# A change to a kernel

A Trainium2 kernel in raw Bass. Each change is traced through the code before it is run; then its result is given, and at the end why.

## The inputs

From the reference program:

~~~python
kernel_name = 'mk_decoder_postln_d1_seqx_r8_ba1f30'
~~~

The reference program's inputs, by name, type and shape:

~~~text
x: float32 [32, 64, 512]
ctx_4096: float32 [32, 64, 512]
L0_attn_q_codes: int32 [512, 4096]
L0_attn_q_scales: float32 [4, 4096]
L0_attn_k_codes: int32 [512, 1024]
L0_attn_k_scales: float32 [4, 1024]
L0_attn_v_codes: int32 [512, 1024]
L0_attn_v_scales: float32 [4, 1024]
L0_attn_o_codes: int32 [4096, 512]
L0_attn_o_scales: float32 [32, 512]
L0_ffn_Wg: float32 [1376, 512]
L0_ffn_Wu: float32 [1376, 512]
L0_ffn_Wd: float32 [512, 1376]
L0_ffn_ag: float32 [1376]
L0_ffn_au: float32 [1376]
L0_ffn_ad: float32 [512]
~~~

## The kernel

This version passes the check below. Parts that the changes do not touch are left out, as marked.

~~~python
import numpy as np
from contextlib import ExitStack
import concourse.bass as bass
from concourse import mybir
F32 = mybir.dt.float32
F16 = mybir.dt.float16
BF16 = mybir.dt.bfloat16
I32 = mybir.dt.int32
ALU = mybir.AluOpType
ACT = mybir.ActivationFunctionType
AX = mybir.AxisListType
P = 128
BATCH, SEQ, HID = 32, 64, 512
NH, NKV, HD = 32, 8, 128
REP = NH // NKV
TOK = BATCH * SEQ
TILES = TOK // P
KC = HID // P
QKV = (REP + 2) * HD
ROT = (REP + 1) * HD
GROUP_W = KC * QKV + REP * HID
CHUNK = 640
# ... lines 23 to 28 stand in the diff
FFN_W = 2 * KC * INTER + IC * HID
FCH = UNITS // STEP - TILES // STEP
WSCALE = 64.0
EPS = 1e-5
def in_range(n, lo, hi):
    return not isinstance(n, int) or lo <= n < hi
def last(end, step):
    return end - step + 1
def above(n, count):
    return not isinstance(n, int) or count > 0
def attention(nc, keep, x_nat, x_t, w_codes, w_scales, cos_d, sin_d, mask_d, ident_d, ffn_d):
    acc, xth, xtl, ffn_w, ident = keep["acc"], keep["xth"], keep["xtl"], keep["ffn_w"], keep["ident"]
    with ExitStack() as ctx:
        def sb(name, shape, dt):
            return ctx.enter_context(nc.sbuf_tensor(name, shape, dt))
        def pb(name, cols):
            return ctx.enter_context(nc.psum_tensor(name, [P, cols], F32))
        def sem(name):
            return ctx.enter_context(nc.semaphore(name))
        wh = sb("wh", [P, 2 * GROUP_W], F16)
        wl = sb("wl", [P, 2 * GROUP_W], F16)
        codes = sb("codes", [P, 2, CHUNK], I32)
# ... lines 51 to 57 stand in the diff
        mask = sb("mask", [P, REP * P], BF16)
        identb = sb("identb", [P, P], BF16)
# ... lines 60 to 77 left out
        ps_s = pb("ps_s", 512)
        ps_p = pb("ps_p", 512)
# ... lines 80 to 86 stand in the diff
        consts = sem("consts")
        xth_ready, xtl_ready = sem("xth_ready"), sem("xtl_ready")
        w32_ready, wh_ready, wl_ready = sem("w32_ready"), sem("wh_ready"), sem("wl_ready")
        ffn_ready = sem("ffn_ready")
# ... lines 91 to 99 left out
        acc_added = sem("acc_added")
# ... lines 101 to 106 left out
        def _(sp):
# ... lines 108 to 116 left out
            for dst, src in ((cos, cos_d), (sin, sin_d), (mask32, mask_d), (ident, ident_d)):
                sp.dma_start(dst[:], src).then_inc(const_in, 16)
            sp.dma_start(acc[:], x_nat.rearrange("t p f -> p t f")).then_inc(x_in, 16)
            with sp.Fori(2, last(NKV * NCHUNK, 2), 2) as c:
                load_chunk(c, 0)
# ... lines 122 to 131 stand in the diff
                        pool.wait_ge(ffn_ready, load_ffn)
                    pool.dma_start(ffn32[:], ffn_d[bass.ds(load_ffn, 1), :, :].rearrange("a p f -> p (a f)")
                                   ).then_inc(ffn_in, 16)
                if in_range(n, 1, UNITS + 1):
                    pool.wait_ge(inv_ready, n)
                    if above(n, n - 1):
                        pool.wait_ge(p_t, n - 1)
                    nc.gpsimd.tensor_tensor(
                        probn[:], prob[:],
                        inv[:, 1 - par, :].unsqueeze(2).to_broadcast([P, REP, P]),
                        ALU.mult).then_inc(prob_ready, 1)
                if in_range(n, 0, UNITS):
                    pool.wait_ge(rot_parts, 2 * n + 2)
                    if above(n, n):
                        pool.wait_ge(qk_t, n)
                    nc.gpsimd.tensor_tensor(rot[:], rot_c[:], rot_s[:], ALU.add).then_inc(rotated, 1)
# ... lines 148 to 154 stand in the diff
                body(n0, False)
            slot(UNITS, 0, None)
        @block.scalar
        def _(act):
            act.wait_ge(const_in, 64)
            nc.scalar.activation(identb[:], ident[:], ACT.Copy)
            nc.scalar.activation(mask[:].rearrange("p (h k) -> p h k", h=REP),
                                 mask32[:].unsqueeze(1).to_broadcast([P, REP, P]), ACT.Copy).then_inc(consts, 1)
            def chunk_high(c, buf):
# ... lines 164 to 175 stand in the diff
                    if above(n, n - 1):
                        act.wait_ge(prob_ready, n - 1)
# ... lines 178 to 195 left out
                if in_range(n, 1, UNITS + 1):
                    act.wait_ge(pv_done, n)
                    nc.scalar.activation(oth[:, 1 - par, :], ps_o[:], ACT.Copy).then_inc(oth_ready, 1)
# ... lines 199 to 212 stand in the diff
                body(n0, False)
            slot(UNITS, 0, None, 0)
        @block.vector
        def _(dve):
            def dequantise(c, buf):
                dve.wait_ge(chunk_in[buf], c // 2 * 32 + 32)
                if above(c, c - 1):
                    dve.wait_ge(wh_ready, c - 1)
                    dve.wait_ge(wl_ready, c - 1)
                nc.vector.scalar_tensor_tensor(w32[:, buf, :], codes[:, buf, :], -8.0, scales[:, buf, :],
                                               ALU.add, ALU.mult).then_inc(w32_ready, 1)
            def chunk_low(c, buf):
                dve.wait_ge(wh_ready, c + 1)
# ... lines 226 to 243 stand in the diff
                                            AX.X, ALU.max, negate=True).then_inc(max_ready, 1)
                if chunk is not None:
                    if above(n, n):
                        dve.wait_ge(qkv_done, n)
                    if above(n, n - 2):
                        dve.wait_ge(out_done, n - 2)
# ... lines 250 to 263 stand in the diff
                        dve.wait_ge(rotated, n)
                    nc.vector.tensor_tensor(rot_c[:], ps_qkv[:, 0:ROT], cos[:], ALU.mult).then_inc(rot_parts, 1)
                    src = ps_qkv[:, 0:ROT].rearrange("p (i two) -> p two i", two=2)
# ... lines 267 to 280 left out
                if in_range(n, 1, UNITS + 1):
                    dve.wait_ge(oth_ready, n)
                    nc.vector.tensor_tensor(otl[:, 1 - par, :], ps_o[:], oth[:, 1 - par, :],
                                            ALU.subtract).then_inc(otl_ready, 1)
                if in_range(n, 0, UNITS):
                    dve.wait_ge(qkh_ready, n + 1)
# ... lines 287 to 311 stand in the diff
                            xh = xth[:, k, bass.ds(xcol(n), P)]
                            xl = xtl[:, k, bass.ds(xcol(n), P)]
# ... lines 314 to 324 left out
                def project(h):
                    if not in_range(n, 2, UNITS + 2):
                        return
                    if h == 0:
                        pe.wait_ge(otl_ready, n - 1)
                        if above(n, n - 2):
                            pe.wait_ge(acc_added, n - 2)
                    w = bass.ds(wcol(n + 2 * TILES - 2, KC * QKV + h * HID), HID)
                    oh = oth[:, par, h * P:(h + 1) * P]
                    nc.tensor.matmul(ps_out[:], oh, wh[:, w], start=(h == 0), stop=False)
                    nc.tensor.matmul(ps_out[:], oh, wl[:, w], start=False, stop=False)
                    m = nc.tensor.matmul(ps_out[:], otl[:, par, h * P:(h + 1) * P], wh[:, w],
                                         start=False, stop=(h == REP - 1))
                    if h == REP - 1:
                        m.then_inc(out_done, 1)
# ... lines 340 to 360 left out
                if in_range(n, 0, UNITS):
# ... lines 362 to 374 left out
                                             stop=(h == REP - 1))
# ... lines 376 to 398 stand in the diff
        dve.wait_ge(sem_dve, n)
    v, root, r, a = (work[:, i, :] for i in range(4))
    step(nc.vector.reciprocal(r, root), count + 1)
    step(nc.vector.tensor_tensor(a, r, r, ALU.mult), count + 2)
    step(nc.vector.tensor_tensor(root, a, v, ALU.mult), count + 3)
    step(nc.vector.tensor_scalar(a, root, -0.5, 1.5, ALU.mult, ALU.add), count + 4)
    step(nc.vector.tensor_tensor(rstd[:], r, a, ALU.mult), count + 5)
    return count + 5
def normalise(nc, out, tile, meanvar, rstd, t):
    mean = meanvar[:, bass.ds(t, 1), 0:1].rearrange("p a f -> p (a f)")
    return nc.vector.tensor_scalar(out, tile, mean, rstd[:, bass.ds(t, 1)], ALU.subtract, ALU.mult)
def cross_attention(nc, keep, ctx_nat, ctx_t):
    acc, ident = keep["acc"], keep["ident"]
    SCALE = float(SEQ) ** -0.5
    VC = SEQ + 1
    FILLS = 7
    with ExitStack() as ctx:
        def sb(name, shape, dt):
            return ctx.enter_context(nc.sbuf_tensor(name, shape, dt))
        def pb(name, cols, dt=F32):
# ... lines 419 to 425 stand in the diff
        identh = sb("identh", [P, P], F16)
        ct32 = sb("ct32", [P, 2, TOK], F32)
        vth = sb("vth", [P, KC, BATCH, VC], F16)
        vtl = sb("vtl", [P, KC, BATCH, SEQ], F16)
        ctx32 = sb("ctx32", [P, 2, HID], F32)
        q_pair = sb("q_pair", [P, 4, HID], F16)
        k_pair = sb("k_pair", [P, 4, HID], F16)
        q_high = sb("q_high", [P, 4, HID], F16)
        k_low = sb("k_low", [P, 4, HID], F16)
# ... lines 435 to 446 left out
        stat = sem("stat1")
        root = sem("root1")
        ct_in = [sem("ct_in0"), sem("ct_in1")]
        vth_ready, vtl_ready = sem("vth_ready"), sem("vtl_ready")
# ... lines 451 to 454 left out
        high_ready, low_ready = sem("high_ready"), sem("low_ready")
# ... lines 456 to 458 left out
        pv_done, inv_ready, un_ready, un_t, x_added = (
            sem("pv_done1"), sem("inv_ready1"), sem("un_ready"), sem("un_t"), sem("x_added"))
        def mine(b):
            return slice(0, SEQ) if b % 2 == 0 else slice(SEQ, P)
        def other(b):
            return slice(SEQ, P) if b % 2 == 0 else slice(0, SEQ)
        block = ctx.enter_context(nc.Block())
        def run(eng, slot, first, end):
            for s in range(first, 4):
                slot(s, s % 4)
            with eng.Fori(4, last(BATCH - 4, 4), 4) as s0:
                for j in range(4):
                    slot(s0 + j, j)
            for s in range(BATCH - 4, end):
# ... lines 473 to 479 stand in the diff
            def load(t, buf):
                if above(t, 2 * t - 2):
                    sp.wait_ge(low_ready, 2 * t - 2)
                sp.dma_start(ctx32[:, buf, :], ctx_nat[bass.ds(t, 1), :, :].rearrange("a p f -> p (a f)")
# ... lines 484 to 489 stand in the diff
        @block.gpsimd
        def _(pool):
# ... lines 492 to 498 left out
            def slot(s, j):
                if in_range(s, 2, BATCH + 2):
                    for mc in range(KC):
                        pool.wait_ge(ph_ready, (s - 2) * KC + mc + 1)
                        nc.gpsimd.tensor_tensor(pl[:, j % 2, mc, :], e32[:, mc % 2, :], ph[:, j % 2, mc, :],
                                                ALU.subtract).then_inc(pl_ready, 1)
            run(pool, slot, 0, BATCH + 2)
# ... lines 506 to 536 stand in the diff
                        if above(c, c - 1):
                            act.wait_ge(pl_ready, c - 1)
                        nc.scalar.activation(e32[:, mc % 2, :], ps_e[mc % 2][:], ACT.Exp,
                                             scale=SCALE).then_inc(exp_ready, 1)
                        if mc == 0 and above(s, s - 3):
# ... lines 542 to 559 stand in the diff
            norm(0)
# ... lines 561 to 577 stand in the diff
                if in_range(s, 1, BATCH + 1):
                    dve.wait_ge(parts_t, s)
                    b1 = (j - 1) % 4
                    at = other(b1).start
# ... lines 582 to 584 left out
                for mc in range(KC):
                    if in_range(s, 0, BATCH):
# ... lines 587 to 594 stand in the diff
                        dve.wait_ge(parts_t, s - 1)
                    nc.vector.tensor_copy(negmax_parts[:, j % 2, :, 0], negmax[:, j % 2, :]).then_inc(parts_ready, 1)
                    dve.wait_ge(parts_ready, 2 * s + 1)
                    nc.vector.tensor_tensor(negmax_parts[:, j % 2, :, 1], negmax[:, j % 2, :],
                                            negmax_parts[:, j % 2, :, 0], ALU.subtract).then_inc(parts_ready, 1)
                if j % 2 == 1 and in_range(s, 5, BATCH + 5):
                    t = (s - 5) // 2
# ... lines 602 to 607 stand in the diff
                    v = ps_v[b3 % 2][:, 0:KC * VC].rearrange("p (n c) -> p n c", n=KC)
                    nc.vector.reciprocal(inv[:, b3 % 2, :], v[:, :, SEQ]).then_inc(inv_ready, 1)
                    dve.wait_ge(inv_ready, s - 2)
                    at = SEQ * (b3 % 2)
# ... lines 612 to 617 stand in the diff
            pe.wait_ge(fills, FILLS)
            pe.wait_ge(ident_ready, 1)
            def attend(s, j, n):
# ... lines 621 to 631 left out
                for mc in range(KC):
                    full, part = out[:, n * VC:(n + 1) * VC], out[:, n * VC:n * VC + SEQ]
                    high = vth[:, mc, bass.ds(s - 3, 1), :].rearrange("p a c -> p (a c)")
# ... lines 635 to 683 left out
                attend(s, j, 3)
# ... lines 685 to 692 stand in the diff
    with ExitStack() as ctx:
        def sb(name, shape, dt):
# ... lines 695 to 729 stand in the diff
                                 ).then_inc(small_in, 16)
# ... lines 731 to 752 stand in the diff
                    act.wait_ge(gu_done, u + 1)
                    nc.scalar.activation(gate[0:r, par, :], ps_g[par][0:r, :], ACT.Silu,
# ... lines 755 to 856 stand in the diff
        def sb(name, shape, dt):
            return ctx.enter_context(nc.sbuf_tensor(name, shape, dt))
        keep = {
            "acc": sb("acc", [P, TILES, HID], F32),
            "xth": sb("xth", [P, KC, TOK], F16),
# ... lines 862 to 867 stand in the diff
        feed_forward(nc, keep, ag_d, au_d, ad_d, out_d)
# ... lines 869 to 883 left out
    rows = o.reshape(NKV, REP, -1, HID).transpose(0, 2, 1, 3)
# ... lines 885 to 897 left out
def kernel(x, ctx_4096, L0_attn_q_codes, L0_attn_q_scales, L0_attn_k_codes, L0_attn_k_scales,
# ... lines 899 to 919 left out
    for name, v in host.items():
        v = np.ascontiguousarray(v)
        arrays[f"in_{name}"] = v
        args[name] = nc.dram_tensor(f"in_{name}", v.shape, mybir.dt.from_np(v.dtype), kind="ExternalInput").ap()
    args["out_d"] = nc.dram_tensor("out_0", (TILES, P, HID), F32, kind="ExternalOutput").ap()
# ... lines 925 to 927 left out
~~~

## The check

Each version is built for the chip and then run in the instruction-level simulator with its race detector on. The run must end, and the outputs must be finite and agree with the reference within bounds. A version can fail by a data race, a semaphore race, a deadlock, NaN or inf, wrong values, a read of memory that it has not written, or a refusal by the build. The simulator fills memory that was never written with NaN and refuses most reads of bytes that still belong to an earlier tile.

## Change 1, to the kernel above

~~~diff
--- before.py
+++ after.py
@@ -23,6 +23,7 @@
 NCHUNK = GROUP_W // CHUNK
 UNITS = NKV * TILES
 STEP = 4
+XB = STEP * P
 INTER = 1376
 IC = -(-INTER // P)
 ILAST = INTER - (IC - 1) * P
@@ -51,7 +52,7 @@
         scales = sb("scales", [P, 2, CHUNK], F32)
         w32 = sb("w32", [P, 2, CHUNK], F32)
         ffn32 = sb("ffn32", [P, CHUNK], F32)
-        xt32 = sb("xt32", [P, TOK], F32)
+        xt32 = sb("xt32", [P, 2, KC, XB], F32)
         cos = sb("cos", [P, ROT], F32)
         sin = sb("sin", [P, ROT], F32)
         mask32 = sb("mask32", [P, P], F32)
@@ -80,7 +81,7 @@
         ps_o = pb("ps_o", 512)
         ps_out = pb("ps_out", 512)
         const_in = sem("const_in")
-        xt_in = sem("xt_in")
+        xt_in = [sem("xt_in0"), sem("xt_in1")]
         x_in = sem("x_in")
         chunk_in = [sem("chunk_in0"), sem("chunk_in1")]
         ffn_in = sem("ffn_in")
@@ -122,10 +123,13 @@
                 load_chunk(c + 1, 1)
         @block.gpsimd
         def _(pool):
-            pool.dma_start(xt32[:], x_t[0, :, :]).then_inc(xt_in, 16)
-            for k in range(1, KC):
-                pool.wait_ge(xtl_ready, k)
-                pool.dma_start(xt32[:], x_t[k, :, :]).then_inc(xt_in, 16)
+            def load_x(i):
+                if i >= 2:
+                    pool.wait_ge(xtl_ready, i - 1)
+                pool.dma_start(xt32[:, i % 2], x_t[:, :, i * XB:(i + 1) * XB].rearrange("k p c -> p k c")
+                               ).then_inc(xt_in[i % 2], 16)
+            load_x(0)
+            load_x(1)
             def slot(n, par, load_ffn):
                 if load_ffn is not None:
                     if above(n, load_ffn):
@@ -148,7 +152,10 @@
             def body(n0, ffn):
                 for j in range(STEP):
                     slot(n0 + j, j % 2, n0 // STEP if ffn and j == 0 else None)
-            body(0, True)
+            for j in range(STEP):
+                slot(j, j % 2, 0 if j == 0 else None)
+                if j + 2 < TOK // XB:
+                    load_x(j + 2)
             with pool.Fori(STEP, last(UNITS - TILES, STEP), STEP) as n0:
                 body(n0, True)
             with pool.Fori(UNITS - TILES, last(UNITS, STEP), STEP) as n0:
@@ -164,12 +171,13 @@
                 act.wait_ge(w32_ready, c + 1)
                 nc.scalar.activation(wh[:, bass.ds(c % (2 * NCHUNK) * CHUNK, CHUNK)], w32[:, buf, :],
                                      ACT.Copy, scale=WSCALE).then_inc(wh_ready, 1)
+            def x_high(i):
+                act.wait_ge(xt_in[i % 2], 16 * (i // 2 + 1))
+                nc.scalar.activation(xth[:, :, i * XB:(i + 1) * XB], xt32[:, i % 2], ACT.Copy).then_inc(xth_ready, 1)
             for c in range(NCHUNK):
                 chunk_high(c, c % 2)
-                if c % 2 == 1:
-                    k = c // 2
-                    act.wait_ge(xt_in, 16 * (k + 1))
-                    nc.scalar.activation(xth[:, k, :], xt32[:], ACT.Copy).then_inc(xth_ready, 1)
+                if c == 0:
+                    x_high(0)
             def slot(n, par, chunk, buf):
                 if in_range(n, 1, UNITS + 1):
                     act.wait_ge(max_ready, n)
@@ -199,14 +207,16 @@
                 if in_range(n, 0, UNITS):
                     act.wait_ge(qk_t, n + 1)
                     nc.scalar.activation(qkh[:], ps_qk[:, 0:ROT], ACT.Copy).then_inc(qkh_ready, 1)
-            def body(n0, chunks):
+            def body(n0, chunks, x_blocks=0):
                 for j in range(STEP):
                     slot(n0 + j, j % 2, n0 // 2 + NCHUNK + j // 2 if chunks and j % 2 == 0 else None, j // 2)
+                    if j + 1 < x_blocks:
+                        x_high(j + 1)
                     if chunks and j == 3:
                         act.wait_ge(ffn_in, n0 // STEP * 16 + 16)
                         nc.scalar.activation(ffn_w[:, bass.ds(n0 // STEP * CHUNK, CHUNK)], ffn32[:],
                                              ACT.Copy).then_inc(ffn_ready, 1)
-            body(0, True)
+            body(0, True, TOK // XB)
             with act.Fori(STEP, last(UNITS - TILES, STEP), STEP) as n0:
                 body(n0, True)
             with act.Fori(UNITS - TILES, last(UNITS, STEP), STEP) as n0:
@@ -226,18 +236,19 @@
                 at = bass.ds(c % (2 * NCHUNK) * CHUNK, CHUNK)
                 nc.vector.scalar_tensor_tensor(wl[:, at], w32[:, buf, :], WSCALE, wh[:, at],
                                                ALU.mult, ALU.subtract).then_inc(wl_ready, 1)
+            def x_low(i):
+                dve.wait_ge(xth_ready, i + 1)
+                at = slice(i * XB, (i + 1) * XB)
+                nc.vector.tensor_tensor(xtl[:, :, at], xt32[:, i % 2], xth[:, :, at],
+                                        ALU.subtract).then_inc(xtl_ready, 1)
             dequantise(0, 0)
             for c in range(NCHUNK):
                 if c + 1 < NCHUNK:
                     dequantise(c + 1, (c + 1) % 2)
                 chunk_low(c, c % 2)
-                if c % 2 == 1:
-                    k = c // 2
-                    dve.wait_ge(xth_ready, k + 1)
-                    nc.vector.tensor_tensor(xtl[:, k, :], xt32[:], xth[:, k, :],
-                                            ALU.subtract).then_inc(xtl_ready, 1)
-            dve.wait_ge(x_in, 16)
-            def slot(n, par, chunk, buf):
+                if c == 0:
+                    x_low(0)
+            def slot(n, par, chunk, buf, final=False):
                 if in_range(n, 1, UNITS + 1):
                     dve.wait_ge(scores, n)
                     nc.vector.tensor_reduce(negmax[:, 1 - par, :], ps_s[:].rearrange("p (h k) -> p h k", h=REP),
@@ -250,14 +261,20 @@
                     dequantise(chunk, buf)
                 if in_range(n, 3, UNITS + 3):
                     dve.wait_ge(out_done, n - 2)
+                    if isinstance(n, int) and n == 3:
+                        dve.wait_ge(x_in, 16)
                     if above(n, n - 3):
                         dve.wait_ge(acc_added, n - 3)
                     tile = acc[:, bass.ds((n + 2 * TILES - 3) % TILES, 1), :].rearrange("p a f -> p (a f)")
                     nc.vector.scalar_tensor_tensor(tile, ps_out[:], 1.0 / WSCALE, tile,
                                                    ALU.mult, ALU.add).then_inc(acc_added, 1)
+                if final:
+                    dve.wait_ge(acc_added, n - 2)
                 if in_range(n, 1, UNITS + 1):
                     dve.wait_ge(exp_ready, n)
                     nc.vector.reciprocal(inv[:, 1 - par, :], sums[:, 1 - par, :]).then_inc(inv_ready, 1)
+                if final:
+                    tile_statistics(nc, acc, keep["stats"], (n + 2 * TILES - 3) % TILES)
                 if in_range(n, 0, UNITS):
                     dve.wait_ge(qkv_done, n + 1)
                     if above(n, n):
@@ -287,25 +304,33 @@
                     nc.vector.tensor_tensor(qkl[:], ps_qk[:, 0:ROT], qkh[:], ALU.subtract).then_inc(qkl_ready, 1)
             def body(n0, chunks):
                 for j in range(STEP):
-                    slot(n0 + j, j % 2, n0 // 2 + NCHUNK + j // 2 if chunks and j % 2 == 0 else None, j // 2)
-            body(0, True)
+                    slot(n0 + j, j % 2, n0 // 2 + NCHUNK + j // 2 if chunks and j % 2 == 0 else None, j // 2,
+                         not chunks)
+            for j in range(STEP):
+                slot(j, j % 2, NCHUNK + j // 2 if j % 2 == 0 else None, j // 2)
+                if j + 1 < TOK // XB:
+                    x_low(j + 1)
             with dve.Fori(STEP, last(UNITS - TILES, STEP), STEP) as n0:
                 body(n0, True)
             with dve.Fori(UNITS - TILES, last(UNITS, STEP), STEP) as n0:
                 body(n0, False)
             for n in range(UNITS, UNITS + 3):
-                slot(n, n % 2, None, 0)
+                slot(n, n % 2, None, 0, True)
         @block.tensor
         def _(pe):
             pe.wait_ge(consts, 1)
             def slot(n, par):
                 if in_range(n, 0, UNITS):
-                    pe.wait_ge(wl_ready, n // TILES * NCHUNK + NCHUNK)
-                    if isinstance(n, int) and n == 0:
-                        pe.wait_ge(xtl_ready, KC)
+                    first = isinstance(n, int) and n == 0
+                    if first:
+                        pe.wait_ge(xtl_ready, 1)
+                    if not first:
+                        pe.wait_ge(wl_ready, n // TILES * NCHUNK + NCHUNK)
                     if above(n, n):
                         pe.wait_ge(vl_ready, n)
                     for k in range(KC):
+                        if first:
+                            pe.wait_ge(wl_ready, -(-(k + 1) * QKV // CHUNK))
                         for w_at, width, ps_at in ((0, 512, 0), (512, QKV - 512, 512)):
                             at = bass.ds(wcol(n, k * QKV + w_at), width)
                             out = ps_qkv[:, ps_at:ps_at + width]
@@ -376,23 +401,22 @@
                     m.then_inc(scores, 1)
             for n in range(STEP):
                 slot(n, n % 2)
+            pe.wait_ge(xtl_ready, TOK // XB)
             with pe.Fori(STEP, last(UNITS, STEP), STEP) as n0:
                 for j in range(STEP):
                     slot(n0 + j, j % 2)
             for n in range(UNITS, UNITS + 2):
                 slot(n, n % 2)
-def norm_statistics(nc, dve, act_wait, acc, stats, meanvar, rstd, work, sem_dve, count):
-    with dve.Fori(0, TILES, 1) as t:
-        nc.vector.bn_stats(stats[:, bass.ds(t, 1), :].rearrange("p a f -> p (a f)"),
-                           acc[:, bass.ds(t, 1), :].rearrange("p a f -> p (a f)")).then_inc(sem_dve, 1)
-    count += TILES
-    dve.wait_ge(sem_dve, count)
-    for t in range(TILES):
+def tile_statistics(nc, acc, stats, t):
+    return nc.vector.bn_stats(stats[:, bass.ds(t, 1), :].rearrange("p a f -> p (a f)"),
+                              acc[:, bass.ds(t, 1), :].rearrange("p a f -> p (a f)"))
+def norm_variance(nc, dve, stats, meanvar, work, sem_dve, count):
+    n = work.shape[2]
+    for t in range(n):
         nc.vector.bn_aggr(meanvar[:, t, :], stats[:, t, :]).then_inc(sem_dve, 1)
-    count += TILES
-    dve.wait_ge(sem_dve, count)
+    dve.wait_ge(sem_dve, count + n)
     nc.vector.tensor_scalar(work[:, 0, :], meanvar[:, :, 1], EPS, None, ALU.add).then_inc(sem_dve, 1)
-    return count + 1
+    return count + n + 1
 def norm_rstd(nc, dve, rstd, work, sem_dve, count):
     def step(ins, n):
         ins.then_inc(sem_dve, 1)
@@ -419,7 +443,7 @@
             return ctx.enter_context(nc.psum_tensor(name, [P, cols], dt))
         def sem(name):
             return ctx.enter_context(nc.semaphore(name))
-        stats = sb("stats1", [P, TILES, 6], F32)
+        stats = keep["stats"]
         meanvar = sb("meanvar1", [P, TILES, 2], F32)
         work = sb("work1", [P, 4, TILES], F32)
         rstd = sb("rstd1", [P, TILES], F32)
@@ -473,7 +497,7 @@
                 slot(s, s % 4)
         @block.sync
         def _(sp):
-            for k in range(KC):
+            def load_t(k):
                 if k >= 2:
                     sp.wait_ge(vtl_ready, k - 1)
                 sp.dma_start(ct32[:, k % 2, :], ctx_t[k, :, :]).then_inc(ct_in[k % 2], 16)
@@ -484,6 +508,8 @@
                              ).then_inc(ctx_in[buf], 16)
             load(0, 0)
             load(1, 1)
+            for k in range(KC):
+                load_t(k)
             with sp.Fori(2, last(TILES, 2), 2) as t:
                 load(t, 0)
                 load(t + 1, 1)
@@ -506,31 +532,29 @@
         @block.scalar
         def _(act):
             nc.scalar.activation(identh[:], ident[:], ACT.Copy).then_inc(ident_ready, 1)
-            for k in range(KC):
-                act.wait_ge(ct_in[k % 2], 16 * (k // 2 + 1))
-                nc.scalar.activation(vth[:, k, :, 0:SEQ], ct32[:, k % 2, :].rearrange("p (b c) -> p b c", b=BATCH),
-                                     ACT.Copy).then_inc(vth_ready, 1)
-            act.wait_ge(stat, 2 * TILES + 1)
+            act.wait_ge(stat, TILES + 1)
             nc.scalar.activation(work[:, 1, :], work[:, 0, :], ACT.Sqrt).then_inc(root, 1)
             def prepare(b, j, part):
-                i = j % 4
                 if part == 0:
                     act.wait_ge(x1_ready, b // 2 + 1)
                     if above(b, KC * (b - 3)):
                         act.wait_ge(s_done, KC * (b - 3))
-                    nc.scalar.activation(q_pair[mine(j), i, :], acc[mine(j), bass.ds(b // 2, 1), :]
-                                         .rearrange("p a f -> p (a f)"), ACT.Copy)
-                    return
-                if part == 1:
+                    nc.scalar.activation(q_pair[mine(j), j, :], acc[mine(j), bass.ds(b // 2, 1), :]
+                                         .rearrange("p a f -> p (a f)"), ACT.Copy).then_inc(high_ready, 1)
+                else:
                     act.wait_ge(ctx_in[j // 2], b // 4 * 16 + 16)
-                half = mine(j) if part == 1 else other(j)
-                e = nc.scalar.activation(k_pair[half, i, :], ctx32[mine(j), j // 2, :], ACT.Copy)
-                if part == 2:
-                    e.then_inc(high_ready, 1)
-            for part in range(3):
-                prepare(0, 0, part)
+                    nc.scalar.activation(k_pair[mine(j), j, :], ctx32[mine(j), j // 2, :],
+                                         ACT.Copy).then_inc(high_ready, 1)
+            def ctx_high(k):
+                act.wait_ge(ct_in[k % 2], 16 * (k // 2 + 1))
+                nc.scalar.activation(vth[:, k, :, 0:SEQ], ct32[:, k % 2, :].rearrange("p (b c) -> p b c", b=BATCH),
+                                     ACT.Copy).then_inc(vth_ready, 1)
+            prepare(0, 0, 0)
+            prepare(0, 0, 1)
             def slot(s, j):
                 for mc in range(KC):
+                    if mc < 2 and in_range(s, 0, BATCH - 1):
+                        prepare(s + 1, (j + 1) % 4, mc)
                     if in_range(s, 2, BATCH + 2):
                         c = (s - 2) * KC + mc
                         act.wait_ge(s_done, c + 1)
@@ -542,18 +566,15 @@
                             act.wait_ge(pv_done, s - 3)
                         act.wait_ge(exp_ready, c + 1)
                         nc.scalar.activation(ph[:, j % 2, mc, :], e32[:, mc % 2, :], ACT.Copy).then_inc(ph_ready, 1)
-                    if mc < 3 and in_range(s, 0, BATCH - 1):
-                        prepare(s + 1, (j + 1) % 4, mc)
+                if isinstance(s, int) and s < 2:
+                    ctx_high(2 * s)
+                    ctx_high(2 * s + 1)
             run(act, slot, 0, BATCH + 2)
         @block.vector
         def _(dve):
-            norm_statistics(nc, dve, None, acc, stats, meanvar, rstd, work, stat, 0)
-            for k in range(KC):
-                dve.wait_ge(vth_ready, k + 1)
-                nc.vector.tensor_tensor(vtl[:, k, :, :], ct32[:, k % 2, :].rearrange("p (b c) -> p b c", b=BATCH),
-                                        vth[:, k, :, 0:SEQ], ALU.subtract).then_inc(vtl_ready, 1)
+            done = norm_variance(nc, dve, stats, meanvar, work, stat, 0)
             dve.wait_ge(root, 1)
-            norm_rstd(nc, dve, rstd, work, stat, 2 * TILES + 1)
+            norm_rstd(nc, dve, rstd, work, stat, done)
             def norm(t):
                 tile = acc[:, bass.ds(t, 1), :].rearrange("p a f -> p (a f)")
                 normalise(nc, tile, tile, meanvar, rstd, t).then_inc(x1_ready, 1)
@@ -561,17 +582,22 @@
             norm(1)
             dve.wait_ge(fills, FILLS)
             def prepare(b, j, part):
-                i = j % 4
                 if part == 0:
-                    dve.wait_ge(high_ready, b + 1)
+                    dve.wait_ge(high_ready, 2 * b + 1)
                     dve.wait_ge(x1_ready, b // 2 + 1)
-                    nc.vector.tensor_tensor(q_pair[other(j), i, :], acc[mine(j), bass.ds(b // 2, 1), :]
-                                            .rearrange("p a f -> p (a f)"), q_pair[mine(j), i, :], ALU.subtract)
+                    nc.vector.tensor_tensor(q_pair[other(j), j, :], acc[mine(j), bass.ds(b // 2, 1), :]
+                                            .rearrange("p a f -> p (a f)"), q_pair[mine(j), j, :], ALU.subtract)
                 elif part == 1:
-                    nc.vector.tensor_tensor(k_low[mine(j), i, :], ctx32[mine(j), j // 2, :],
-                                            k_pair[mine(j), i, :], ALU.subtract)
+                    nc.vector.tensor_copy(q_high[mine(j), j, :], q_pair[mine(j), j, :])
+                    dve.wait_ge(high_ready, 2 * b + 2)
+                    nc.vector.tensor_copy(k_pair[other(j), j, :], k_pair[mine(j), j, :])
                 else:
-                    nc.vector.tensor_copy(q_high[mine(j), i, :], q_pair[mine(j), i, :]).then_inc(low_ready, 1)
+                    nc.vector.tensor_tensor(k_low[mine(j), j, :], ctx32[mine(j), j // 2, :],
+                                            k_pair[mine(j), j, :], ALU.subtract).then_inc(low_ready, 1)
+            def ctx_low(k):
+                dve.wait_ge(vth_ready, k + 1)
+                nc.vector.tensor_tensor(vtl[:, k, :, :], ct32[:, k % 2, :].rearrange("p (b c) -> p b c", b=BATCH),
+                                        vth[:, k, :, 0:SEQ], ALU.subtract).then_inc(vtl_ready, 1)
             for part in range(3):
                 prepare(0, 0, part)
             def slot(s, j):
@@ -587,8 +613,11 @@
                         dve.wait_ge(smax_done, s * KC + mc + 1)
                         nc.vector.tensor_reduce(negmax[:, j % 2, mc:mc + 1], ps_s[mc % 2][:], AX.X, ALU.max,
                                                 negate=True).then_inc(max_ready, 1)
-                    if mc < 3 and in_range(s, 0, BATCH - 1):
-                        prepare(s + 1, (j + 1) % 4, mc)
+                    if mc > 0 and in_range(s, 0, BATCH - 1):
+                        prepare(s + 1, (j + 1) % 4, mc - 1)
+                if isinstance(s, int) and s < 2:
+                    ctx_low(2 * s)
+                    ctx_low(2 * s + 1)
                 if in_range(s, 0, BATCH):
                     dve.wait_ge(max_ready, KC * (s + 1))
                     if above(s, s - 1):
@@ -602,6 +631,7 @@
                     dve.wait_ge(un_t, t + 1)
                     tile = acc[:, bass.ds(t, 1), :].rearrange("p a f -> p (a f)")
                     nc.vector.tensor_tensor(tile, ps_x[:], tile, ALU.add).then_inc(x_added, 1)
+                    dve.wait_ge(x_added, t + 1)
                 if in_range(s, 3, BATCH + 3):
                     b3 = (j - 3) % 4
                     dve.wait_ge(pv_done, s - 2)
@@ -612,6 +642,8 @@
                     nc.vector.tensor_tensor(un[:, b3 // 2, :, at:at + SEQ], v[:, :, 0:SEQ],
                                             inv[:, b3 % 2, :].unsqueeze(2).to_broadcast([P, KC, SEQ]),
                                             ALU.mult).then_inc(un_ready, 1)
+                if j % 2 == 1 and in_range(s, 5, BATCH + 5):
+                    tile_statistics(nc, acc, stats, (s - 5) // 2)
             run(dve, slot, 0, BATCH + 4)
         @block.tensor
         def _(pe):
@@ -685,8 +717,10 @@
             run(pe, slot, 0, BATCH + 4)
 def feed_forward(nc, keep, ag_d, au_d, ad_d, out_d):
     acc, xth, xtl, ffn_w, ident = keep["acc"], keep["xth"], keep["xtl"], keep["ffn_w"], keep["ident"]
-    GROUPS = TOK // 512
-    GT = TILES // GROUPS
+    GT = 4
+    GROUPS = TILES // GT
+    GTOK = GT * P
+    T_AT = {3 + 2 * i: i for i in range(GT)}
     w_gate = ffn_w[:, 0:KC * INTER].rearrange("p (k i) -> p k i", k=KC)
     w_up = ffn_w[:, KC * INTER:2 * KC * INTER].rearrange("p (k i) -> p k i", k=KC)
     w_down = ffn_w[:, 2 * KC * INTER:FFN_W].rearrange("p (c h) -> p c h", c=IC)
@@ -695,35 +729,41 @@
             return ctx.enter_context(nc.sbuf_tensor(name, shape, dt))
         def sem(name):
             return ctx.enter_context(nc.semaphore(name))
-        stats = sb("stats2", [P, TILES, 6], F32)
+        stats = keep["stats"]
         meanvar = sb("meanvar2", [P, TILES, 2], F32)
         work = sb("work2", [P, 4, TILES], F32)
         rstd = sb("rstd2", [P, TILES], F32)
+        stats3 = sb("stats3", [P, GT, 6], F32)
+        meanvar3 = sb("meanvar3", [P, GT, 2], F32)
+        work3 = sb("work3", [P, 4, GT], F32)
+        rstd3 = sb("rstd3", [P, GT], F32)
         ag = sb("ag", [P, IC], F32)
         au = sb("au", [P, IC], F32)
         ad = sb("ad", [P, HID], F32)
-        gate = sb("gate", [P, 2, 512], F32)
-        h32 = sb("h32", [P, 2, 512], F32)
-        hh = sb("hh", [P, 2, 512], F16)
-        hl = sb("hl", [P, 2, 512], F16)
-        y = sb("y", [P, 2, HID], F32)
+        gate = sb("gate", [P, 2, GTOK], F32)
+        h32 = sb("h32", [P, 2, GTOK], F32)
+        hh = sb("hh", [P, 2, GTOK], F16)
+        hl = sb("hl", [P, 2, GTOK], F16)
+        y = sb("y", [P, GT, HID], F32)
         staged = sb("staged", [P, 2, HID], F32)
         banks = [ctx.enter_context(nc.psum_tensor(f"ps_c{i}", [P, 512], F32)) for i in range(8)]
-        ps_g, ps_u, ps_d = banks[0:2], banks[2:4], banks[4:8]
-        stat, root = sem("stat2"), sem("root2")
+        ps_g, ps_u, ps_t, ps_d = banks[0:2], banks[2], banks[3], banks[4:8]
+        stat, root, stat3, root3 = sem("stat2"), sem("root2"), sem("stat3"), sem("root3")
         small_in = sem("small_in")
         x2_ready, x2_t, x2h_ready, x2l_ready = sem("x2_ready"), sem("x2_t"), sem("x2h_ready"), sem("x2l_ready")
         gu_done, gate_ready, h32_ready, hh_ready, hl_ready = (
             sem("gu_done"), sem("gate_ready"), sem("h32_ready"), sem("hh_ready"), sem("hl_ready"))
-        down_done, y_ready, y_added = sem("down_done"), sem("y_ready"), sem("y_added")
+        down_done, y_ready, y_added, y_stats = sem("down_done"), sem("y_ready"), sem("y_added"), sem("y_stats")
         x3_ready, out_sent = sem("x3_ready"), sem("out_sent")
         block = ctx.enter_context(nc.Block())
         def rows(ic):
             return P if ic < IC - 1 else ILAST
+        def tile_of(t):
+            return acc[:, bass.ds(t, 1), :].rearrange("p a f -> p (a f)")
         @block.sync
         def _(sp):
-            for v, src in ((ag, ag_d), (au, au_d)):
-                with nc.allow_non_contiguous_dma("one column per chunk"):
+            with nc.allow_non_contiguous_dma("one column per chunk"):
+                for v, src in ((ag, ag_d), (au, au_d)):
                     sp.dma_start(v[:, 0:IC - 1], src[0:(IC - 1) * P].rearrange("(c p) -> p c", p=P)
                                  ).then_inc(small_in, 16)
                     sp.dma_start(v[0:ILAST, IC - 1:IC], src[(IC - 1) * P:INTER].rearrange("(p c) -> p c", c=1)
@@ -731,22 +771,21 @@
             sp.dma_start(ad[:], ad_d.rearrange("(a f) -> a f", a=1).to_broadcast([P, HID])).then_inc(small_in, 16)
             with sp.Fori(0, TILES, 1) as t:
                 sp.wait_ge(x3_ready, t + 1)
-                sp.dma_start(out_d[bass.ds(t, 1), :, :].rearrange("a p f -> p (a f)"),
-                             acc[:, bass.ds(t, 1), :].rearrange("p a f -> p (a f)")).then_inc(out_sent, 16)
+                sp.dma_start(out_d[bass.ds(t, 1), :, :].rearrange("a p f -> p (a f)"), tile_of(t)
+                             ).then_inc(out_sent, 16)
             sp.wait_ge(out_sent, 16 * TILES)
         @block.scalar
         def _(act):
-            act.wait_ge(stat, 2 * TILES + 1)
+            act.wait_ge(stat, TILES + 1)
             nc.scalar.activation(work[:, 1, :], work[:, 0, :], ACT.Sqrt).then_inc(root, 1)
-            def high(t, j):
+            def high(t):
                 act.wait_ge(x2_t, t + 1)
-                nc.scalar.activation(xth[:, :, bass.ds(t * P, P)], ps_g[j][:].rearrange("p (k c) -> p k c", k=KC),
+                nc.scalar.activation(xth[:, :, bass.ds(t * P, P)], ps_t[:].rearrange("p (k c) -> p k c", k=KC),
                                      ACT.Copy).then_inc(x2h_ready, 1)
-            with act.Fori(0, last(TILES, 2), 2) as t:
-                high(t, 0)
-                high(t + 1, 1)
-            act.wait_ge(small_in, 80)
-            with act.Fori(0, GROUPS, 1) as g:
+            def root_of(g):
+                act.wait_ge(stat3, 10 * g + GT + 1)
+                nc.scalar.activation(work3[:, 1, :], work3[:, 0, :], ACT.Sqrt).then_inc(root3, 1)
+            def group(g, finish, prepare):
                 for ic in range(IC):
                     r, par = rows(ic), ic % 2
                     u = g * IC + ic
@@ -755,102 +794,154 @@
                                          scale=ag[0:r, ic:ic + 1]).then_inc(gate_ready, 1)
                     act.wait_ge(h32_ready, u + 1)
                     nc.scalar.activation(hh[0:r, par, :], h32[0:r, par, :], ACT.Copy).then_inc(hh_ready, 1)
-            act.wait_ge(stat, 4 * TILES + 7)
-            nc.scalar.activation(work[:, 1, :], work[:, 0, :], ACT.Sqrt).then_inc(root, 1)
+                    if prepare and ic in T_AT:
+                        high((g + 1) * GT + T_AT[ic])
+                    if finish and ic == GT + 1:
+                        root_of(g - 1)
+            for t in range(GT):
+                high(t)
+            act.wait_ge(small_in, 80)
+            group(0, False, True)
+            with act.Fori(1, GROUPS - 1, 1) as g:
+                group(g, True, True)
+            group(GROUPS - 1, True, False)
+            root_of(GROUPS - 1)
         @block.vector
         def _(dve):
-            n = norm_statistics(nc, dve, None, acc, stats, meanvar, rstd, work, stat, 0)
+            n = norm_variance(nc, dve, stats, meanvar, work, stat, 0)
             dve.wait_ge(root, 1)
-            n = norm_rstd(nc, dve, rstd, work, stat, n)
-            def norm(t):
-                tile = acc[:, bass.ds(t, 1), :].rearrange("p a f -> p (a f)")
-                return normalise(nc, tile, tile, meanvar, rstd, t)
-            def low(t, j):
+            norm_rstd(nc, dve, rstd, work, stat, n)
+            def norm(t, j):
                 if above(t, t - 1):
                     dve.wait_ge(x2_t, t - 1)
-                tile = acc[:, bass.ds(t, 1), :].rearrange("p a f -> p (a f)")
-                normalise(nc, staged[:, j, :], tile, meanvar, rstd, t)
-                norm(t).then_inc(x2_ready, 1)
+                normalise(nc, staged[:, j, :], tile_of(t), meanvar, rstd, t).then_inc(x2_ready, 1)
+                normalise(nc, tile_of(t), tile_of(t), meanvar, rstd, t)
+            def low(t):
                 dve.wait_ge(x2h_ready, t + 1)
-                nc.vector.tensor_tensor(xtl[:, :, bass.ds(t * P, P)], ps_g[j][:].rearrange("p (k c) -> p k c", k=KC),
+                nc.vector.tensor_tensor(xtl[:, :, bass.ds(t * P, P)], ps_t[:].rearrange("p (k c) -> p k c", k=KC),
                                         xth[:, :, bass.ds(t * P, P)], ALU.subtract).then_inc(x2l_ready, 1)
-            low(0, 0)
-            low(1, 1)
-            with dve.Fori(2, last(TILES, 2), 2) as t:
-                low(t, 0)
-                low(t + 1, 1)
-            dve.wait_ge(small_in, 80)
-            with dve.Fori(0, GROUPS, 1) as g:
+            def scaled(g):
+                dve.wait_ge(down_done, g + 1)
+                for tt in range(GT):
+                    nc.vector.tensor_tensor(y[:, tt, :], ps_d[tt][:], ad[:], ALU.mult).then_inc(y_ready, 1)
+            def added(g, tt):
+                t = g * GT + tt
+                dve.wait_ge(y_ready, t + 1)
+                nc.vector.tensor_tensor(tile_of(t), y[:, tt, :], tile_of(t), ALU.add).then_inc(y_added, 1)
+            def measured(g, tt):
+                nc.vector.bn_stats(stats3[:, tt, :], tile_of(g * GT + tt)).then_inc(y_stats, 1)
+            def variance(g):
+                norm_variance(nc, dve, stats3, meanvar3, work3, stat3, 10 * g)
+            def deviation(g):
+                dve.wait_ge(root3, g + 1)
+                norm_rstd(nc, dve, rstd3, work3, stat3, 10 * g + GT + 1)
+            def send(g, tt):
+                t = g * GT + tt
+                normalise(nc, tile_of(t), tile_of(t), meanvar3, rstd3, tt).then_inc(x3_ready, 1)
+            def group(g, finish, prepare):
+                if finish:
+                    scaled(g - 1)
                 for ic in range(IC):
                     r, par = rows(ic), ic % 2
                     u = g * IC + ic
+                    if finish and 1 <= ic <= GT:
+                        dve.wait_ge(y_added, (g - 1) * GT + ic)
+                    if finish and ic == GT + 1:
+                        dve.wait_ge(y_stats, g * GT)
                     dve.wait_ge(gate_ready, u + 1)
-                    nc.vector.scalar_tensor_tensor(h32[0:r, par, :], ps_u[par][0:r, :], au[0:r, ic:ic + 1],
+                    nc.vector.scalar_tensor_tensor(h32[0:r, par, :], ps_u[0:r, :], au[0:r, ic:ic + 1],
                                                    gate[0:r, par, :], ALU.mult, ALU.mult).then_inc(h32_ready, 1)
                     dve.wait_ge(hh_ready, u + 1)
                     nc.vector.tensor_tensor(hl[0:r, par, :], h32[0:r, par, :], hh[0:r, par, :],
                                             ALU.subtract).then_inc(hl_ready, 1)
-                dve.wait_ge(down_done, g + 1)
-                for tt in range(GT):
-                    t = g * GT + tt
-                    nc.vector.tensor_tensor(y[:, tt % 2, :], ps_d[tt][:], ad[:], ALU.mult).then_inc(y_ready, 1)
-                    dve.wait_ge(y_ready, t + 1)
-                    tile = acc[:, bass.ds(t, 1), :].rearrange("p a f -> p (a f)")
-                    nc.vector.tensor_tensor(tile, y[:, tt % 2, :], tile, ALU.add).then_inc(y_added, 1)
-            dve.wait_ge(y_added, TILES)
-            n = norm_statistics(nc, dve, None, acc, stats, meanvar, rstd, work, stat, n)
-            dve.wait_ge(root, 2)
-            n = norm_rstd(nc, dve, rstd, work, stat, n)
-            with dve.Fori(0, TILES, 1) as t:
-                norm(t).then_inc(x3_ready, 1)
+                    if prepare:
+                        if ic in T_AT:
+                            low((g + 1) * GT + T_AT[ic])
+                        if ic + 2 in T_AT:
+                            norm((g + 1) * GT + T_AT[ic + 2], T_AT[ic + 2] % 2)
+                    if finish:
+                        if ic < GT:
+                            added(g - 1, ic)
+                        if 1 <= ic <= GT:
+                            measured(g - 1, ic - 1)
+                        if ic == GT + 1:
+                            variance(g - 1)
+                        if ic == GT + 2:
+                            deviation(g - 1)
+                        if GT + 3 <= ic < 2 * GT + 3:
+                            send(g - 1, ic - GT - 3)
+            norm(0, 0)
+            for t in range(1, GT):
+                norm(t, t % 2)
+                low(t - 1)
+            low(GT - 1)
+            dve.wait_ge(small_in, 80)
+            group(0, False, True)
+            with dve.Fori(1, GROUPS - 1, 1) as g:
+                group(g, True, True)
+            group(GROUPS - 1, True, False)
+            scaled(GROUPS - 1)
+            for tt in range(GT):
+                added(GROUPS - 1, tt)
+                dve.wait_ge(y_added, (GROUPS - 1) * GT + tt + 1)
+                measured(GROUPS - 1, tt)
+            dve.wait_ge(y_stats, TILES)
+            variance(GROUPS - 1)
+            deviation(GROUPS - 1)
+            for tt in range(GT):
+                send(GROUPS - 1, tt)
         @block.tensor
         def _(pe):
             def transpose(t, j):
                 pe.wait_ge(x2_ready, t + 1)
-                if above(t, t - 1):
-                    pe.wait_ge(x2l_ready, t - 1)
+                if above(t, t):
+                    pe.wait_ge(x2l_ready, t)
                 for k in range(KC):
-                    m = nc.tensor.transpose(ps_g[j][:, k * P:(k + 1) * P],
-                                            staged[:, j, k * P:(k + 1) * P], ident[:])
+                    m = nc.tensor.transpose(ps_t[:, k * P:(k + 1) * P], staged[:, j, k * P:(k + 1) * P], ident[:])
                 m.then_inc(x2_t, 1)
-            transpose(0, 0)
-            transpose(1, 1)
-            with pe.Fori(2, last(TILES, 2), 2) as t:
-                transpose(t, 0)
-                transpose(t + 1, 1)
-            pe.wait_ge(x2l_ready, TILES)
             def down(g, ic):
                 r, par = rows(ic), ic % 2
                 pe.wait_ge(hl_ready, g * IC + ic + 1)
                 for tt in range(GT):
+                    if ic == 0 and above(g, GT * (g - 1) + tt + 1):
+                        pe.wait_ge(y_ready, GT * (g - 1) + tt + 1)
                     c = slice(tt * P, (tt + 1) * P)
                     nc.tensor.matmul(ps_d[tt][:], hh[0:r, par, c], w_down[0:r, ic, :], start=(ic == 0), stop=False)
                     m = nc.tensor.matmul(ps_d[tt][:], hl[0:r, par, c], w_down[0:r, ic, :], start=False,
                                          stop=(ic == IC - 1))
                 if ic == IC - 1:
                     m.then_inc(down_done, 1)
-            def group(g):
+            def project(g, ic, out, w):
+                r = rows(ic)
+                c = slice(ic * P, ic * P + r)
+                for k in range(KC):
+                    nc.tensor.matmul(out[0:r, :], w[:, k, c], xth[:, k, bass.ds(g * GTOK, GTOK)],
+                                     start=(k == 0), stop=False)
+                    m = nc.tensor.matmul(out[0:r, :], w[:, k, c], xtl[:, k, bass.ds(g * GTOK, GTOK)],
+                                         start=False, stop=(k == KC - 1))
+                return m
+            def group(g, prepare):
+                pe.wait_ge(x2l_ready, GT * (g + 1))
                 for ic in range(IC):
-                    r, par = rows(ic), ic % 2
-                    c = slice(ic * P, ic * P + r)
-                    free = g * IC + ic - 1 if ic >= 2 else g * IC
+                    u = g * IC + ic
+                    if prepare and ic in T_AT:
+                        transpose((g + 1) * GT + T_AT[ic], T_AT[ic] % 2)
+                    free = u - 1 if ic >= 2 else u - ic
                     if above(g, free):
-                        pe.wait_ge(h32_ready, free)
-                    for out, w in ((ps_g, w_gate), (ps_u, w_up)):
-                        for k in range(KC):
-                            nc.tensor.matmul(out[par][0:r, :], w[:, k, c], xth[:, k, bass.ds(g * 512, 512)],
-                                             start=(k == 0), stop=False)
-                            m = nc.tensor.matmul(out[par][0:r, :], w[:, k, c], xtl[:, k, bass.ds(g * 512, 512)],
-                                                 start=False, stop=(k == KC - 1))
-                    m.then_inc(gu_done, 1)
-                    if ic == 1 and above(g, GT * g):
-                        pe.wait_ge(y_added, GT * g)
+                        pe.wait_ge(gate_ready, free)
+                    project(g, ic, ps_g[ic % 2], w_gate)
+                    if above(g, u):
+                        pe.wait_ge(h32_ready, u)
+                    project(g, ic, ps_u, w_up).then_inc(gu_done, 1)
                     if ic >= 1:
                         down(g, ic - 1)
                 down(g, IC - 1)
-            group(0)
-            with pe.Fori(1, GROUPS, 1) as g:
-                group(g)
+            for t in range(GT):
+                transpose(t, t % 2)
+            group(0, True)
+            with pe.Fori(1, GROUPS - 1, 1) as g:
+                group(g, True)
+            group(GROUPS - 1, False)
 def decoder_layer(nc, x_nat, x_t, ctx_nat, ctx_t, w_codes, w_scales, ffn_d, ag_d, au_d, ad_d,
                   cos_d, sin_d, mask_d, ident_d, out_d):
     with ExitStack() as ctx:
@@ -862,6 +953,7 @@
             "xtl": sb("xtl", [P, KC, TOK], F16),
             "ffn_w": sb("ffn_w", [P, FCH * CHUNK], F16),
             "ident": sb("ident", [P, P], F32),
+            "stats": sb("stats", [P, TILES, 6], F32),
         }
         attention(nc, keep, x_nat, x_t, w_codes, w_scales, cos_d, sin_d, mask_d, ident_d, ffn_d)
         cross_attention(nc, keep, ctx_nat, ctx_t)
~~~

### Trace

1. The diff in order.
- Attention: `xt32` becomes `[P, 2, KC, XB]` with XB = 512; `xt_in` becomes a pair; the load, `x_high` and `x_low` go by token block, not by k.
- Vector slot: the `x_in` wait moves to n == 3; `final` adds an `acc_added` wait and `tile_statistics` into `keep["stats"]`.
- Tensor slot 0: waits `xtl_ready` 1 and a per-k `wl_ready`; `xtl_ready` 4 comes before the Fori.
- `norm_statistics` splits into `tile_statistics` and `norm_variance`.
- Cross attention: shared stats, reordered loads, `high_ready` counted twice per b, k_pair's other half now written by Vector, statistics taken late in the slot.
- Feed forward: banks regrouped (`ps_g` 2, `ps_u` 1, `ps_t` 1, `ps_d` 4), third norm per group, `y` has GT slots.
- `keep` gains `stats`, `[P, 16, 6]` F32.

2. Sizes. TOK = 2048, TILES = 16, UNITS = 128, KC = 4, QKV = 768, GROUP_W = 3072 + 2048 = 5120, NCHUNK = 8. IC = 11, ILAST = 96. `xt32` grows from 8192 to 2·4·512·4 = 16384 bytes per partition. Attention, in bytes: acc 32768, xth and xtl 16384 each, FFN_W = 2·4·1376 + 11·512 = 16640 columns, FCH = 32 − 4 = 28, so 28·640·2 = 35840 for ffn_w, ident 512, stats 384: 102272. wh and wl 20480 each, codes, scales and w32 5120 each, ffn32 2560, xt32 16384, cos and sin 5·128·4 = 2560 each, mask32 512, mask 1024, identb 256: 82176. Together 184448; lines 60 to 77 are left out. They hold rot_c, rot_s, rot (2560 each if F32), qkh, qkl (1280 each if 16-bit), prob, probn (about 2048 each), inv, sums and small ones, oth/otl (2048 each). A plausible 20 to 25 KiB lands near the limit of about 208 KiB. The total cannot be formed; the printed part leaves about 28,400 bytes.

3. Block loads. `load_x(0)`, `load_x(1)` fill both buffers. After slot 0 `load_x(2)` waits `xtl_ready` 1, after slot 1 `load_x(3)` waits 2. x_high(2) waits xt_in[0] ≥ 32, whose second increment is issued only after xtl_ready 1, which implies x_high(0) passed 16. Does the DMA overwrite a read? xtl 1 follows xth 1, so both readers of buffer 0 ended. The destination `xt32[:, i % 2]` is [P, 4, 512], the source p k c: matching shapes with a contiguous last dim.

4. Can startup deadlock? Vector runs x_low(0) after chunk_low(0), needing xth 1, which Scalar gives after chunk_high(0). Scalar's chunk_high(c) then needs w32_ready. Slot 0 of Pool needs rot_parts 2, from Vector slot 0, which needs qkv_done 1, from Tensor with xtl 1 and wl ceil((k+1)·768/640) = 2, 3, 4, 5. All eight come from the prologue. `load_x(2)` after Pool slot 0 needs only xtl 1. Scalar's x_high(1) after slot 0 needs load 1, at hand. Scalar x_high(2) after slot 1 needs load_x(2), issued after Pool slot 0; Pool slot 0 needs rot parts, and `load_ffn` at 0 skips its wait. Vector x_low(2) after slot 1 needs xth 3. x_high(3) after slot 2 needs load_x(3), after Pool slot 1, which waits inv_ready 1 and rot_parts 4, both in Vector slot 1. No cycle.

5. Does slot n = 0..3 read only loaded tokens? Units map to tiles by n % 16 through `xcol`, so units 0 to 3 read columns 0 to 511, block 0. Slot 0 waits wl for k up to 5 chunks; projection with chunks 5 to 8 (columns 3072 on) begins at n = 2. Slot 1 waits wl ≥ 8 before that. The Fori waits xtl 4. Closed.

6. acc and `x_in`: acc is read first by Vector at n = 3, where the wait of 16 stands in the same slot. Final statistics: in slots n = 112 on, the tile is (n − 3) % 16. At n = 112, `final` is true because chunks is False, and tile 13 gets early statistics with unit 109, one head group short. Slots 125 to 127 and 128 to 130 redo it: n = 125 adds unit 122; tile 13 belongs to unit 125, added at n = 128, which computes tile 13 again. The last writes are for n = 115..130, units 112..127, tiles 0..15. The early ones are overwritten on Vector. Is the overwrite a WAW race? Vector's own waits order the two writes: the next slot's `acc_added ≥ n − 2` is met by an add issued after the early statistics. The wait `acc_added ≥ n − 2` orders the add before the read.

7. Stats cross into the next phase: the block's end closes that. The first norm count: bn_aggr gives 16, then wait 16, add gives 17; Scalar waits TILES + 1 = 17; `norm_rstd` starts at 17 and waits 18 to 22. norm(0) follows it; whether the last step's wait is inside the helper is shown by `step`, which waits after each increment.

8. Cross attention `high_ready`: q for b makes 2b + 1, k makes 2b + 2. Vector part 0 waits 2b + 1; part 1 copies q_high, same-engine only from Scalar's q half, then waits 2b + 2. k_pair other half is written by Vector; Tensor's waits are in lines 635 to 683, which the diff leaves unchanged, so they presumably wait low_ready b + 1, attached to part 2, last in order. The old low_ready was on Vector's last op too, covering the earlier unsignalled Vector writes, and Scalar's k half through high_ready. Reuse of k_pair[j] by Vector at b: Scalar's part 0 waits s_done KC·(b − 3), and Vector follows through high_ready.

9. Does s_done 4(b − 3) cover the slot? Slot j was used by b − 4, done when s_done ≥ 4(b − 3). `above(b, KC * (b - 3))` skips only b ≤ 3. Scalar order changed: prepare(s + 1) at mc now precedes the exp of (s − 2, mc). It needs s_done 4(s − 2), that is, units through s − 3, finished earlier. Closed. ctx_in reuse waits low_ready 2t − 2, still the last reader, k_pair's Scalar copy being before it.

10. ct32 loads now follow load(0), load(1); load_t(2) waits vtl 1, from ctx_low(0) at the end of Vector's slot-0 mc loop. Scalar's ctx_high(0), (1) sit after its slot 0, (2), (3) after slot 1. vtl is needed by `attend`, s ≥ 3. The SP Fori load(2) waits low 2, after load_t(3) waits vtl 2, from slot 0. Scalar slot 1 prepares b = 2, ctx buffer 1, loaded at the start. Scalar slot 2 prepares b = 3; slot 3 b = 4 needs load(2). Vector slot 0 needs smax_done 1 to 4 and prepare(1), both free of ct32. Closed.

11. The fills: the columns of ones in vth are Pool's, unchanged. Tile addition: the x_added wait t + 1 precedes the statistics; the tile is (s − 5) // 2, and s ends at BATCH + 3 = 35, giving t = 15. The last has s = 35, j = 3, odd. Good. Inside the Fori s is symbolic: `(s - 5) // 2` already existed there.

12. Feed forward. T_AT = {3:0, 5:1, 7:2, 9:3}. GROUPS = 4. norm runs at ic = 1, 3, 5, 7 with low at 3, 5, 7, 9. Tensor transposes at ic 3 with x2_ready, from Vector at ic 1: Vector ic 1 needs gu_done 2, issued before. ps_t single bank: transpose(t) waits x2l_ready t. Transpose at ic 5 needs low at Vector ic 3, which follows high on Scalar at ic 3; Vector ic 3 needs gate_ready for u = 3, and gu_done of ic 3 comes from Tensor after its transpose at ic 3. No cycle. `staged` slot j: norm(t) waits x2_t t − 1, covering t − 2.

13. Does the startup order hold? norm(1), low(0), norm(2) waiting x2_t 1, and so on: Tensor transpose(1) waits x2l 1, x2_ready 2. Closed.

14. ps_g: gate u − 2 is free at gate_ready u − 1; at ic 0 and 1 `free = u - ic` = 11g, the whole previous group, covering both since IC is odd. ps_u waits h32_ready u. hh/hl reuse: with par repeated between ic 10 and the next group's ic 0, Scalar's hh write at u follows gu_done u + 1, which at ic 0 follows down(g−1, 10). For ic = 2, gu_done 3 precedes down(1) but follows down(0) from ic 1; par 0's last reader. Tensor increments complete in order. Closed. `gate` reuse: gate at u needs h32 u − 1 done; Scalar waited h32_ready u earlier.

15. ps_d: down(g, 0) waits y_ready 4(g − 1) + tt + 1, and `scaled(g − 1)` runs at the start of Vector's group g, waiting down_done g. y written by scaled(g − 1) after added(g − 2) read it earlier on Vector. Wait values: at ic 1 y_added (g − 1)·4 + 1, from added at ic 0. measured(ic − 1) follows. y_stats ≥ 4g at ic 5. variance adds 5, then rstd 5: 10 per group; Scalar waits 10g + 5. Scalar's root_of at ic 5 comes after its gate and hh; Vector's variance at ic 5 after hl, deviation at ic 6. Scalar proceeds to ic 6 after root. No cycle. variance ends without a wait, and Scalar waits for it.

16. send at ic 7..10, four tiles, normalises in place; x3_ready 1..16 in order. norm for the next group at ic 1, 3, 5, 7 rewrites tiles of group g + 1, before added there a group later. The second, unsignalled normalise in norm writes acc; added comes a group later behind many Vector waits, and Vector waits in between include completions of later Vector increments. For the last norm at ic 7, hl_ready is not waited by Vector, but h32_ready flows through hh_ready. Closed. The first normalise reading acc and the second overwriting it are read-then-write in program order, with no wait between.

17. stats3 rewritten by measured(g) while bn_aggr of the prior group read it: stat3 waited. work3 columns: `n = work.shape[2]` is 4. Counts close, with g symbolic in `10 * g + GT + 1` as plain arithmetic.

18. Forecast: the riskiest new access is Vector's `acc` statistics in slots under `final`, closed by `dve.wait_ge(acc_added, n - 2)`. The unformed SBUF total is the leftover doubt. A pass is expected.

Verdict before the run: it passes the check (chance of passing: 77 in 100).

### Result

The version passed the check.

## Why change 1 passed

A near version deadlocked:

~~~text
DeadlockException: Deadlock detected!
simulate(): machine quiescent with 45 timeline(s) still parked — deadlock:
  core 0 I-2331: parked on SemWait { wait: SyncWait { sync_type: semaphore, id: 140, ant_name: Some("vtl_ready"), wait_mode: sem_ge_imm, wait_value: Some(1), wait_reg: None }, receive_overhead_ns: 0 }
  core 0 I-2381: parked on SemWait { wait: SyncWait { sync_type: semaphore, id: 155, ant_name: Some("ph_ready"), wait_mode: sem_ge_imm, wait_value: Some(1), wait_reg: None }, receive_overhead_ns: 35 }
[cut]
~~~

From that version to this one (the hunks that bear on the fault; 8 others are left out):

~~~diff
--- before.py
+++ after.py
@@ -497,5 +498,5 @@
         @block.sync
         def _(sp):
-            for k in range(KC):
+            def load_t(k):
                 if k >= 2:
                     sp.wait_ge(vtl_ready, k - 1)
@@ -508,4 +509,6 @@
             load(0, 0)
             load(1, 1)
+            for k in range(KC):
+                load_t(k)
             with sp.Fori(2, last(TILES, 2), 2) as t:
                 load(t, 0)
~~~

The order in which the sync queue issues the cross-attention loads could most easily have broken. `load_t(2)` starts with `sp.wait_ge(vtl_ready, k - 1)`, which is 1. This change moves the first `vtl_ready` increment to `ctx_low(0)`, at the end of Vector's slot-0 `mc` loop. Before that slot, Vector's `prepare(0, 0, 1)` waits `high_ready` 2. Scalar gives it only after `act.wait_ge(ctx_in[j // 2], b // 4 * 16 + 16)`, so `load(0, 0)` must be issued first.

The passing version issues `load(0, 0)` and `load(1, 1)`, then `for k in range(KC): load_t(k)`. When sync parks on `vtl_ready`, the context tiles are already requested.

The near version ran the `k` loop first. The message shows I-2331 parked on `vtl_ready` with wait value 1, which fits its k = 2 wait. `load(0, 0)` stood behind that wait, so Scalar, Vector and `ctx_low(0)` could not proceed. I-2381, on `ph_ready` 1, is likely Pool's first wait on `ph_ready`, stuck downstream.

The deciding rule comes from the code: a queue stopped at a wait issues nothing behind it, and the awaited increment depends on a load behind it.

On a chip. No chip run of this version is shown, and a pass in the simulator leaves that open.

The trace in hindsight. The forecast was right. Step 10 decided it: it puts the `ct32` loads after `load(0)` and `load(1)` and follows `vtl_ready` 1 and 2 to slot 0. It does not spell out the cycle of the reverse order, and step 18 names another access as riskiest.

Step 6 is false in "Slots 125 to 127 and 128 to 130 redo it": 125 to 127 compute tiles 10 to 12; tile 13 is redone only at 128. Step 16 is false in "added comes a group later": tiles normalised in group g are added in group g + 2, or in the tail.

Step 8 presumed Tensor's waits in left-out lines; step 11's fill columns and step 2's remaining buffers were also unseen. The pass settles the space doubt for the build.

To carry over. When a change moves the producer of a semaphore later in an engine's program, check every queue that waits on it for loads, issued behind that wait, that the producer now needs.
